# Reordering the end of layer 1: last window's row sums, residual rows and stores on SP, VectorE and TensorE

A Trainium2 kernel in raw Bass, reviewed for correctness before it was run.

## The reference

~~~python
import numpy as np
import jax
import jax.numpy as jnp
def _softmax(x, axis=-1):
    return jax.nn.softmax(x, axis=axis)
def _gelu(x):
    return jax.nn.gelu(x, approximate=True)
def _silu(x):
    return jax.nn.silu(x)
def _sigmoid(x):
    return jax.nn.sigmoid(x)
def _layernorm(x, axis=-1, eps=1e-05):
    m = jnp.mean(x, axis=axis, keepdims=True)
    v = jnp.var(x, axis=axis, keepdims=True)
    return (x - m) / jnp.sqrt(v + eps)
def _scatter_add(tgt, idx, src, axis=0):
    return tgt.at[idx].add(src)
def _segment_sum(src, seg, n):
    return jax.ops.segment_sum(src, seg, n)
kernel_name = 'mk_gps_d1_gnn_r8_fda3bc'
def setup_inputs(seed: int=0):
    np.random.seed(seed)
    _w = jnp.asarray
    def _rec_inputs():
        import jax
        import jax.numpy as jnp
        _gk = jax.random.key(seed)
        x = -0.000124 + 1 * jax.random.normal(jax.random.fold_in(_gk, 1), (6250, 256), jnp.float32)
        src = jax.random.randint(jax.random.fold_in(_gk, 2), (200000,), 0, 6250, jnp.int32)
        dst = jax.random.randint(jax.random.fold_in(_gk, 3), (200000,), 0, 6250, jnp.int32)
        _o = jnp.argsort(dst, stable=True)
        src = src[_o]
        dst = dst[_o]
        edge_weight = jax.random.uniform(jax.random.fold_in(_gk, 12), (200000,), jnp.float32, 0.0, 0.999999)
        return (x, src, dst, edge_weight)
    x, src, dst, edge_weight = _rec_inputs()
    def _L0_gnn_setup():
        import jax, jax.numpy as jnp
        import numpy as np
        N_NODES = 18870
        N_EDGES = 150000
        DIM = 256
        EPS = 1e-05
        def _layer_norm(x, g, b):
            mu = jnp.mean(x, axis=-1, keepdims=True)
            var = jnp.mean(jnp.square(x - mu), axis=-1, keepdims=True)
            return (x - mu) * jax.lax.rsqrt(var + EPS) * g + b
        def _gcn_conv(x, edge_index, edge_weight, W, b):
            n = x.shape[0]
            row, col = (edge_index[0], edge_index[1])
            loop = jnp.arange(n, dtype=row.dtype)
            row = jnp.concatenate([row, loop])
            col = jnp.concatenate([col, loop])
            ew = jnp.concatenate([edge_weight, jnp.ones((n,), dtype=x.dtype)])
            deg = jax.ops.segment_sum(ew, col, num_segments=n)
            dis = jnp.where(deg > 0, jax.lax.rsqrt(jnp.where(deg > 0, deg, 1.0)), 0.0)
            norm = dis[row] * ew * dis[col]
            h = x @ W.T
            msg = h[row] * norm[:, None]
            out = jax.ops.segment_sum(msg, col, num_segments=n)
            return out + b
        def _block(x, edge_index, edge_weight, g, bln, W, b):
            h = _layer_norm(x, g, bln)
            h = _gcn_conv(h, edge_index, edge_weight, W, b)
            h = jax.nn.relu(h)
            return x + h
        key = jax.random.key(seed)
        ks = jax.random.split(key, 8)
        s = 0.05
        return {'x': jax.random.normal(ks[0], (N_NODES, DIM), dtype=jnp.float32), 'edge_index': jax.random.randint(ks[1], (2, N_EDGES), 0, N_NODES, dtype=jnp.int64) if jax.config.jax_enable_x64 else jax.random.randint(ks[1], (2, N_EDGES), 0, N_NODES).astype(jnp.int32), 'edge_weight': jax.random.uniform(ks[2], (N_EDGES,), dtype=jnp.float32), 'ln6_g': jnp.ones((DIM,), jnp.float32), 'ln6_b': jnp.zeros((DIM,), jnp.float32), 'W6': jax.random.normal(ks[3], (DIM, DIM), jnp.float32) * s, 'b6': jnp.zeros((DIM,), jnp.float32), 'ln7_g': jnp.ones((DIM,), jnp.float32), 'ln7_b': jnp.zeros((DIM,), jnp.float32), 'W7': jax.random.normal(ks[4], (DIM, DIM), jnp.float32) * s, 'b7': jnp.zeros((DIM,), jnp.float32), 'Wp': jax.random.normal(ks[5], (DIM, DIM), jnp.float32) * s, 'bp': jnp.zeros((DIM,), jnp.float32)}
    _L0_gnn_all = _L0_gnn_setup()
    _L0_gnn_in = {k: v for k, v in _L0_gnn_all.items() if k in ('ln6_g', 'ln6_b', 'W6', 'b6', 'ln7_g', 'ln7_b', 'W7', 'b7', 'Wp', 'bp')}
    del _L0_gnn_all
    def _L0_mix_setup():
        import jax, jax.numpy as jnp
        import numpy as np
        NHEAD = 8
        ATT_EPS = 1e-06
        LN_EPS = 1e-05
        def _layernorm(x, g, b):
            mu = jnp.mean(x, axis=-1, keepdims=True)
            var = jnp.mean(jnp.square(x - mu), axis=-1, keepdims=True)
            return (x - mu) * jax.lax.rsqrt(var + LN_EPS) * g + b
        key = jax.random.key(seed)
        ks = jax.random.split(key, 7)
        N, L, C = (4, 2048, 256)
        s = 1.0 / np.sqrt(C)
        return {'x': jax.random.normal(ks[0], (N, L, C), jnp.float32), 'Wq': jax.random.normal(ks[1], (C, C), jnp.float32) * s, 'Wk': jax.random.normal(ks[2], (C, C), jnp.float32) * s, 'Wv': jax.random.normal(ks[3], (C, C), jnp.float32) * s, 'Wm': jax.random.normal(ks[4], (C, C), jnp.float32) * s, 'W1': jax.random.normal(ks[5], (2 * C, 2 * C), jnp.float32) * (1.0 / np.sqrt(2 * C)), 'W2': jax.random.normal(ks[6], (2 * C, C), jnp.float32) * (1.0 / np.sqrt(2 * C)), 'g1': jnp.ones((C,), jnp.float32), 'b1': jnp.zeros((C,), jnp.float32), 'g2': jnp.ones((C,), jnp.float32), 'b2': jnp.zeros((C,), jnp.float32)}
    _L0_mix_all = _L0_mix_setup()
    _L0_mix_in = {k: v for k, v in _L0_mix_all.items() if k in ('Wq', 'Wk', 'Wv', 'Wm', 'W1', 'W2', 'g1', 'b1', 'g2', 'b2')}
    del _L0_mix_all
    def _L0_ffn_setup():
        import jax, jax.numpy as jnp
        import numpy as np
        B, S, D, E, H, K = (4, 512, 256, 8, 512, 2)
        key = jax.random.key(seed)
        ks = jax.random.split(key, 6)
        x = jax.random.normal(ks[0], (B, S, D), jnp.float32)
        Wg = jax.random.normal(ks[1], (D, E), jnp.float32) * 0.02
        bg = jnp.zeros((E,), jnp.float32)
        W1 = jax.random.normal(ks[2], (E, D, H), jnp.float32) * 0.02
        b1 = jnp.zeros((E, H), jnp.float32)
        W2 = jax.random.normal(ks[3], (E, H, D), jnp.float32) * 0.02
        b2 = jnp.zeros((E, D), jnp.float32)
        return {'x': x, 'Wg': Wg, 'bg': bg, 'W1': W1, 'b1': b1, 'W2': W2, 'b2': b2}
    _L0_ffn_all = _L0_ffn_setup()
    _L0_ffn_in = {k: v for k, v in _L0_ffn_all.items() if k in ('Wg', 'bg', 'W1', 'b1', 'W2', 'b2')}
    del _L0_ffn_all
    return {'x': x, 'src': src, 'dst': dst, 'edge_weight': edge_weight, 'L0_gnn_ln6_g': _L0_gnn_in['ln6_g'], 'L0_gnn_ln6_b': _L0_gnn_in['ln6_b'], 'L0_gnn_W6': _L0_gnn_in['W6'], 'L0_gnn_b6': _L0_gnn_in['b6'], 'L0_gnn_ln7_g': _L0_gnn_in['ln7_g'], 'L0_gnn_ln7_b': _L0_gnn_in['ln7_b'], 'L0_gnn_W7': _L0_gnn_in['W7'], 'L0_gnn_b7': _L0_gnn_in['b7'], 'L0_gnn_Wp': _L0_gnn_in['Wp'], 'L0_gnn_bp': _L0_gnn_in['bp'], 'L0_mix_Wq': _L0_mix_in['Wq'], 'L0_mix_Wk': _L0_mix_in['Wk'], 'L0_mix_Wv': _L0_mix_in['Wv'], 'L0_mix_Wm': _L0_mix_in['Wm'], 'L0_mix_W1': _L0_mix_in['W1'], 'L0_mix_W2': _L0_mix_in['W2'], 'L0_mix_g1': _L0_mix_in['g1'], 'L0_mix_b1': _L0_mix_in['b1'], 'L0_mix_g2': _L0_mix_in['g2'], 'L0_mix_b2': _L0_mix_in['b2'], 'L0_ffn_Wg': _L0_ffn_in['Wg'], 'L0_ffn_bg': _L0_ffn_in['bg'], 'L0_ffn_W1': _L0_ffn_in['W1'], 'L0_ffn_b1': _L0_ffn_in['b1'], 'L0_ffn_W2': _L0_ffn_in['W2'], 'L0_ffn_b2': _L0_ffn_in['b2']}
def reference(x, src, dst, edge_weight, L0_gnn_ln6_g, L0_gnn_ln6_b, L0_gnn_W6, L0_gnn_b6, L0_gnn_ln7_g, L0_gnn_ln7_b, L0_gnn_W7, L0_gnn_b7, L0_gnn_Wp, L0_gnn_bp, L0_mix_Wq, L0_mix_Wk, L0_mix_Wv, L0_mix_Wm, L0_mix_W1, L0_mix_W2, L0_mix_g1, L0_mix_b1, L0_mix_g2, L0_mix_b2, L0_ffn_Wg, L0_ffn_bg, L0_ffn_W1, L0_ffn_b1, L0_ffn_W2, L0_ffn_b2):
    import jax
    import jax.numpy as jnp
    def _L0_gnn_ref(x, edge_index, edge_weight, ln6_g, ln6_b, W6, b6, ln7_g, ln7_b, W7, b7, Wp, bp):
        import jax, jax.numpy as jnp
        import numpy as np
        N_NODES = 18870
        N_EDGES = 150000
        DIM = 256
        EPS = 1e-05
        def _layer_norm(x, g, b):
            mu = jnp.mean(x, axis=-1, keepdims=True)
            var = jnp.mean(jnp.square(x - mu), axis=-1, keepdims=True)
            return (x - mu) * jax.lax.rsqrt(var + EPS) * g + b
        def _gcn_conv(x, edge_index, edge_weight, W, b):
            n = x.shape[0]
            row, col = (edge_index[0], edge_index[1])
            loop = jnp.arange(n, dtype=row.dtype)
            row = jnp.concatenate([row, loop])
            col = jnp.concatenate([col, loop])
            ew = jnp.concatenate([edge_weight, jnp.ones((n,), dtype=x.dtype)])
            deg = jax.ops.segment_sum(ew, col, num_segments=n)
            dis = jnp.where(deg > 0, jax.lax.rsqrt(jnp.where(deg > 0, deg, 1.0)), 0.0)
            norm = dis[row] * ew * dis[col]
            h = x @ W.T
            msg = h[row] * norm[:, None]
            out = jax.ops.segment_sum(msg, col, num_segments=n)
            return out + b
        def _block(x, edge_index, edge_weight, g, bln, W, b):
            h = _layer_norm(x, g, bln)
            h = _gcn_conv(h, edge_index, edge_weight, W, b)
            h = jax.nn.relu(h)
            return x + h
        x = _block(x, edge_index, edge_weight, ln6_g, ln6_b, W6, b6)
        x = _block(x, edge_index, edge_weight, ln7_g, ln7_b, W7, b7)
        return x @ Wp.T + bp
    def _L0_mix_ref(x, Wq, Wk, Wv, Wm, W1, W2, g1, b1, g2, b2):
        import jax, jax.numpy as jnp
        import numpy as np
        NHEAD = 8
        ATT_EPS = 1e-06
        LN_EPS = 1e-05
        def _layernorm(x, g, b):
            mu = jnp.mean(x, axis=-1, keepdims=True)
            var = jnp.mean(jnp.square(x - mu), axis=-1, keepdims=True)
            return (x - mu) * jax.lax.rsqrt(var + LN_EPS) * g + b
        N, L, C = x.shape
        H = NHEAD
        D = C // H
        q = (x @ Wq).reshape(N, L, H, D)
        k = (x @ Wk).reshape(N, L, H, D)
        v = (x @ Wv).reshape(N, L, H, D)
        Q = jax.nn.elu(q) + 1.0
        K = jax.nn.elu(k) + 1.0
        v = v / L
        KV = jnp.einsum('nshd,nshv->nhdv', K, v)
        Z = 1.0 / (jnp.einsum('nlhd,nhd->nlh', Q, K.sum(axis=1)) + ATT_EPS)
        msg = jnp.einsum('nlhd,nhdv,nlh->nlhv', Q, KV, Z) * L
        msg = msg.reshape(N, L, C) @ Wm
        msg = _layernorm(msg, g1, b1)
        h = jnp.concatenate([x, msg], axis=-1) @ W1
        h = jax.nn.relu(h) @ W2
        msg = _layernorm(h, g2, b2)
        return x + msg
    def _L0_ffn_ref(x, Wg, bg, W1, b1, W2, b2):
        import jax, jax.numpy as jnp
        import numpy as np
        B, S, D, E, H, K = (4, 512, 256, 8, 512, 2)
        Bv, Sv, Dv = x.shape
        gate_scores = x @ Wg + bg
        _, idx = jax.lax.top_k(gate_scores, K)
        mask = jax.nn.one_hot(idx, E, dtype=x.dtype).sum(axis=-2)
        xf = x.reshape(-1, Dv)
        mf = mask.reshape(-1, E)
        h = jax.nn.gelu(jnp.einsum('td,edh->teh', xf, W1) + b1[None], approximate=False)
        y = jnp.einsum('teh,ehd->ted', h, W2) + b2[None]
        out = jnp.einsum('ted,te->td', y, mf)
        return out.reshape(Bv, Sv, Dv)
    edge_index = jnp.stack([src, dst])
    xn = _layernorm(x, axis=-1)
    x = x + _L0_gnn_ref(xn, edge_index, edge_weight, L0_gnn_ln6_g, L0_gnn_ln6_b, L0_gnn_W6, L0_gnn_b6, L0_gnn_ln7_g, L0_gnn_ln7_b, L0_gnn_W7, L0_gnn_b7, L0_gnn_Wp, L0_gnn_bp) + _L0_mix_ref(xn[None], L0_mix_Wq, L0_mix_Wk, L0_mix_Wv, L0_mix_Wm, L0_mix_W1, L0_mix_W2, L0_mix_g1, L0_mix_b1, L0_mix_g2, L0_mix_b2)[0]
    x = x + _L0_ffn_ref(_layernorm(x, axis=-1)[None], L0_ffn_Wg, L0_ffn_bg, L0_ffn_W1, L0_ffn_b1, L0_ffn_W2, L0_ffn_b2)[0]
    return x
_drawn_inputs = setup_inputs
def setup_inputs(seed=0):
    import zlib
    import numpy as np
    out = dict(_drawn_inputs(seed))
    spreads = {'L0_gnn_ln6_g': (1.0, 0.6),
     'L0_gnn_ln6_b': (0.0, 0.32),
     'L0_gnn_b6': (0.0, 0.314),
     'L0_gnn_ln7_g': (1.0, 0.6),
     'L0_gnn_ln7_b': (0.0, 0.38),
     'L0_gnn_b7': (0.0, 0.321),
     'L0_gnn_bp': (0.0, 0.1),
     'L0_mix_g1': (1.0, 0.2),
     'L0_mix_b1': (0.0, 0.1),
     'L0_mix_g2': (1.0, 0.2),
     'L0_mix_b2': (0.0, 0.1),
     'L0_ffn_bg': (0.0, 0.1),
     'L0_ffn_b1': (0.0, 0.548),
     'L0_ffn_b2': (0.0, 0.1)}
    factors = {}
    for name, (base, spread) in spreads.items():
        noise = np.random.default_rng([zlib.crc32(name.encode()), seed]).standard_normal(out[name].shape)
        drawn = base * np.exp(spread * noise) if base else spread * noise
        out[name] = jnp.asarray(drawn.astype(out[name].dtype))
    for name, factor in factors.items():
        out[name] = (out[name] * factor).astype(out[name].dtype)
    return out
~~~

## The kernel before

This version passed the check below.

Parts that the change does not touch are left out, as marked.

~~~python
from contextlib import ExitStack
import numpy as np
import concourse.bass as bass
from concourse import mybir
ALU = mybir.AluOpType
ACT = mybir.ActivationFunctionType
AX = mybir.AxisListType
F32 = mybir.dt.float32
I32 = mybir.dt.int32
BF16 = mybir.dt.bfloat16
F16 = mybir.dt.float16
P = 128
N_NODES, N_EDGES, D = 6250, 200000, 256
KB = D // P
W = -(-N_NODES // P)
NCH = -(-N_EDGES // P)
U = 4
PIECES = 8
PARTS_L1 = 4
CH = 32
SIDE = 2
USES = CH + 2 * SIDE
GROUPS = USES // U
LAST_CH = NCH - CH * (W - 1)
LAST_USES = LAST_CH + SIDE
SLOTS = CH
S_SLOTS = 18
STASH, STASH_AT = 3, 10
STAGES = 8
NSTASH = STASH * W
EARLY_STASH = 2 * STAGES
BEFORE_ROWS = (104, 111, 118, 125, 134, 134, 140, 140)
SELF_FIRST = 4
DEG = USES
PACK = 4
FRONT = 8
NCOL = -(-(NCH + 1) // 8) * 8
NO_EDGES = NCH
SEGS = 2 * W
OVER_MAX = SEGS * NCOL
OVER_LINKS = 10
OVER_BLOCK, OVER_INDEX, OVER_SPREAD, OVER_SUM = 5, 7, 9, 10
RB = -(-NCH // P)
assert CH * W >= NCH and 0 < LAST_CH <= CH and USES % U == 0 and USES % S_SLOTS == 0 and SIDE <= FRONT
DCOL = NCOL + 2 * FRONT
EDGE_LINKS = 4
HEADS, HD = 8, 32
HPB = P // HD
NE, HID = 8, 512
HBLK = HID // P
EW_COLS = NE * (KB * HID + HBLK * D)
EW_STEP = -(-EW_COLS // W // 8) * 8
Z_UP, W_UP, H_UP = 1024.0, 1024.0, 256.0
HALVES = ((0, 0), (0, 1), (1, 0))
EPS = 1e-5
ATT_EPS = 1e-6
Q, QN = 4, P // 4
PARTS = 3
XG = 7
X_FIRST = 3
CUTS = (0, 4 * XG, 6 * XG, W)
H_DVE = CUTS[2] - XG
SCALE_FROM = 34
RSQRT_BITS = 0x5F3759DF
NEWTON = 3
PREP = 2 + Q + 9
LN_LINKS = 5 + 3 * NEWTON
L1_LINKS = 3 * LN_LINKS + 6
L1_FIRST = 4
FIRST_LOADS, LATER_LOADS = 6, 14
LATE = NE // 2
N_CONSTS = 30
TURN = 6
ROOT_LINKS = 9 + 3 * NEWTON
# ... lines 75 to 82 left out
def gps_kernel(nc, x, src_cols, dst_cols, ew_cols, dst_rows, vecs, W6T, W7T, WpT, Wq, Wk, Wv, Wm, W1, W2,
               ln_cols, mix_cols, Wg, bg, eW, eb1, eb2, out):
    with ExitStack() as ctx:
        def sb(name, shape, dt=F32):
            return ctx.enter_context(nc.sbuf_tensor(name, shape, dt))
        sems = {}
        class Sems:
            def __getitem__(self, name):
                if name not in sems:
                    sems[name] = ctx.enter_context(nc.semaphore(name))
# ... lines 93 to 95 left out
        h1_d = nc.dram_tensor("h1_d", [(W + 2) * P, D], F32).ap()
        h2_d = nc.dram_tensor("h2_d", [(W + 2) * P, D], F32).ap()
        x1_d = nc.dram_tensor("x1_d", [(W + 1) * P, D], F32).ap()
        r_d = nc.dram_tensor("r_d", [(W + 1) * P, D], F32).ap()
        self1_d = nc.dram_tensor("self1_d", [(W + 2) * P, D], F32).ap()
        stash_d = nc.dram_tensor("stash_d", [NSTASH * P, D], F32).ap()
        slo_d = nc.dram_tensor("slo_d", [NSTASH, P], F32).ap()
        self2_d = nc.dram_tensor("self2_d", [(W + 2) * P, D], F32).ap()
        def rows(table, block):
            return table[bass.ds(block * P, P), :]
        ident = sb("ident", [P, P])
# ... lines 107 to 166 left out
        bank = [ctx.enter_context(nc.psum_tensor(f"bank{i}", [P, 512], F32)) for i in range(8)]
# ... lines 168 to 175 left out
        def col(ap, shape):
            return ap.to_broadcast(shape)
        flat_gs = gs[:, :, :].rearrange("p a b -> p (a b)")
        flat_ss = ss[:, :, :].rearrange("p a b -> p (a b)")
        stage = [a[:, :] for a in (*t_a, *t_c, xn_keep)] + [a[:, :, :].rearrange("p k n -> p (k n)") for a in (mT, nT, zT)]
        touch = [flat_ss[:, i * W * RB:(i + 1) * W * RB].rearrange("p (w b) -> p w b", w=W) for i in range(3)]
        assert 3 * W * RB <= S_SLOTS * P
        dst_i = dst_f[:, :].bitcast(I32)
        xh = experts[:, 0:W * D].rearrange("p (t d) -> p t d", t=W)
        class Carve:
            def __init__(self, flat, at, end):
                self.flat, self.at, self.end = flat, at, end
            def take(self, n, dt=F32):
                words = n if dt == F32 else -(-n // 2)
                piece = self.flat[:, self.at:self.at + words]
                self.at += words
                assert self.at <= self.end
                return piece if dt == F32 else piece.bitcast(dt)
        ffn_room = Carve(w1[:, :, :].rearrange("p k n -> p (k n)"), 0, 2 * KB * HID)
        hT = [hT0]
# ... lines 196 to 223 left out
        def deg_bank(b):
            return bank[4 * b][:, 0:PARTS * Q * PACK]
        own_q, own_n = dst_q[:, FRONT:FRONT + NCOL], dst_n[:, FRONT:FRONT + NCOL]
        ew_bf = [ew_parts[:, a, FRONT:FRONT + NCOL] for a in range(PARTS)]
        ew_rest = flat_ss[:, 0:NCOL]
        block = ctx.enter_context(nc.Block())
        def expert_of(w, k):
            return (w, k + LATE) if k < NE - LATE else (w + 1, k - (NE - LATE))
        (AT_STEP, AT_SEG, AT_HIGH) = range(3)
        (CELL_COUNT, CELL_SEG, CELL_BLOCK) = range(3)
        OVER_TABLES = 4
        def over_count(eng):
            return eng.value_load(over_cell[0:1, CELL_COUNT:CELL_COUNT + 1], min_val=1, max_val=OVER_MAX)
        def over_step(turn, n, t, step):
            ahead = 1 + (turn - 1) * OVER_LINKS if turn else 0
            return n * (turn * OVER_LINKS) + t * OVER_LINKS + (ahead + 1 + step)
        def stashed(layer, n):
            return layer == 0 and STASH_AT <= n < STASH_AT + STASH
        def staged(k):
            return len(range(k, NSTASH, STAGES))
        def chunk_turn(layer, w, n):
            if STASH_AT <= n < STASH_AT + STASH:
                return w
            return (staged(n) if n < STAGES else 0) + layer * (W if n < LAST_CH else W - 1) + w
        @block.sync
        def _(sp):
# ... lines 250 to 261 left out
            def stash_rows(i):
                sp.wait_ge(s[f"main_in{i % STAGES}"], 16 * (i // STAGES + 1))
                sp.dma_start(rows(stash_d, i), stage[i % STAGES]).then_inc(s[f"stage_out{i % STAGES // 2}"], 16)
            def low_ids(row):
                sp.dma_start(slo[:, :], slo_d[bass.ds(row * STASH, STASH), :].rearrange("j p -> (j p)").unsqueeze(0)
# ... lines 267 to 287 left out
            for table, b in ((h1_d, 0), (h1_d, W + 1), (h2_d, W + 1), (self1_d, W + 1), (self2_d, W + 1), (x1_d, W),
                             (r_d, 0)):
                sp.dma_start(rows(table, b), zero_tile[:, :]).then_inc(s["blank_out"], 16)
            for i, (t, a) in enumerate(((wp, WpT), (wq, Wq), (wv, Wv), (wm, Wm), (w2, W2))):
                weight(t, a, s["later_in"])
# ... lines 293 to 328 left out
            stash_load(0)
            sp.dma_start(u1[:, :], rows(x, 0)).then_inc(s["row_in"], 16)
            def over(turn, table):
                n = over_count(sp)
# ... lines 333 to 340 left out
                    sp.wait_ge(s["over_out"], (base + t) * 16 + 16)
                    sp.sem_inc(s["gate"], 1)
            sp.wait_ge(s["self1_out"], 16 * (W // XG + 1))
            over(1, self1_d)
            sp.dma_start(hself[:, :], rows(self1_d, 1)).then_inc(s["self_in"], 16)
            def window1(w, first=False, last=False):
                before, here, after, piece = w * P - P, w * P, (w + 1) * P, w * EW_STEP
                if not isinstance(w, int):
                    before, here, after, piece = (sp.snap(v) for v in (before, here, after, piece))
                sp.wait_ge(s["ew_low"], w)
                sp.dma_start(ew_in[:, :], eW[:, bass.ds(piece, EW_STEP)]).then_inc(s["experts_in"], 16)
                if not first:
                    sp.wait_ge(s["acc_read"], w)
                    sp.dma_start(hself[:, :], self1_d[bass.ds(after, P), :]).then_inc(s["self_in"], 16)
                if not last:
                    sp.wait_ge(s["look_ps"], w + 1)
                    low_ids(w + 1 if isinstance(w, int) else sp.snap(w + 1))
                if not first:
                    sp.wait_ge(s["x1_done"], w)
                    sp.dma_start(x1_d[bass.ds(before, P), :], u5[:, :]).then_inc(s["x1_out"], 16)
                sp.dma_start(u2[:, :], x[bass.ds(here, P), :]).then_inc(s["other_in"], 16)
                if not last:
                    sp.wait_ge(s["xn1_tp"], w + 1)
                    sp.wait_ge(s["xn_kept"], w + 1)
                    sp.dma_start(u1[:, :], x[bass.ds(after, P), :]).then_inc(s["row_in"], 16)
                    sp.wait_ge(s["main_used"], w * USES + (STASH_AT + STASH + SIDE + S_SLOTS))
                    stash_load(w + 1 if isinstance(w, int) else sp.snap(w + 1))
                sp.wait_ge(s["h2_done"], w + 1)
                sp.dma_start(h2_d[bass.ds(here, P), :], u4[:, :]).then_inc(s["h2_out"], 16)
                sp.dma_start(self2_d[bass.ds(here, P), :], u4[:, :]).then_inc(s["h2_out"], 16)
                if not first:
                    sp.wait_ge(s["r_done"], w)
                    sp.dma_start(r_d[bass.ds(here, P), :], u6[:, :]).then_inc(s["r_out"], 16)
            window1(0, first=True)
            with sp.Fori(1, W - 1) as w:
                window1(w)
            window1(W - 1, last=True)
            sp.wait_ge(s["h2_done"], W + 1)
            sp.dma_start(rows(h2_d, W), u4[:, :]).then_inc(s["h2_out"], 16)
            sp.dma_start(rows(self2_d, W), u4[:, :]).then_inc(s["h2_out"], 16)
            sp.wait_ge(s["x1_done"], W)
            sp.dma_start(rows(x1_d, W - 1), u5[:, :]).then_inc(s["x1_out"], 16)
            sp.wait_ge(s["h2_out"], 32 * (W + 1))
            sp.sem_inc(s["table"], 1)
            sp.dma_start(u2[:, :], rows(r_d, 0)).then_inc(s["other_in"], 16)
            sp.wait_ge(s["x1_out"], 16 * W)
            sp.wait_ge(s["xn1_tp"], W)
            sp.wait_ge(s["xn_kept"], W)
            sp.dma_start(u1[:, :], rows(x1_d, 0)).then_inc(s["row_in"], 16)
            over(2, self2_d)
            sp.wait_ge(s["self_in"], 16 * W)
            sp.wait_ge(s["acc_read"], W)
            sp.dma_start(hself[:, :], rows(self2_d, 1)).then_inc(s["self_in"], 16)
            sp.wait_ge(s["r_done"], W)
            sp.dma_start(rows(r_d, W), u6[:, :]).then_inc(s["r_out"], 16)
            sp.wait_ge(s["r_out"], 16 * W)
            def out_tile(w):
                sp.wait_ge(s["facc"], (NE + 1) * (w + 1))
                sp.dma_start(rows(out, w), u8[:, :]).then_inc(s["out_stored"], 16)
            def r_tile(w):
                sp.wait_ge(s["x3_done"], w)
                sp.dma_start(u2[:, :], rows(r_d, w)).then_inc(s["other_in"], 16)
            def block2(w, first=False):
                here, nxt, nxt2 = w * P, (w + 1) * P, (w + 2) * P
                if not isinstance(w, int):
                    here, nxt, nxt2 = (sp.snap(v) for v in (here, nxt, nxt2))
                if not first:
                    sp.wait_ge(s["x3_done"], w)
                    sp.dma_start(u2[:, :], r_d[bass.ds(here, P), :]).then_inc(s["other_in"], 16)
                sp.wait_ge(s["facc"], (NE + 1) * (w + 1))
                sp.dma_start(out[bass.ds(here, P), :], u8[:, :]).then_inc(s["out_stored"], 16)
                sp.wait_ge(s["acc_read"], W + w + 1)
                sp.dma_start(hself[:, :], self2_d[bass.ds(nxt2, P), :]).then_inc(s["self_in"], 16)
                sp.wait_ge(s["x2_done"], w + 2)
                sp.dma_start(u1[:, :], x1_d[bass.ds(nxt, P), :]).then_inc(s["row_in"], 16)
# ... lines 416 to 425 left out
        def _(pool):
# ... lines 427 to 468 left out
            const(pool.affine_select(out=headmask[:, :], in_=headmask[:, :], compare_op=ALU.is_ge, fill=0.0,
                                     base=HD - 1, pattern=[[HD, HPB]], channel_multiplier=-1))
            assert n == N_CONSTS
            def stash(i):
                c = i // STASH * CH + STASH_AT + i % STASH
# ... lines 474 to 489 left out
            def gathers(layer, table):
                pool.wait_ge(s["table"], layer + 1)
                over(layer + 1, table)
                for c in range(NCH):
# ... lines 494 to 496 left out
                    if n >= CH - SIDE:
                        pool.wait_ge(s["main_used"], g * USES + (n - (CH - SIDE)) + 1 + S_SLOTS)
                    elif g:
                        pool.wait_ge(s["main_used"], (g - 1) * USES + n + SIDE + 1 + S_SLOTS)
                    pool.indirect_dma_start(
                        gs[:, n, :], None, table[:, :],
# ... lines 503 to 508 left out
        def _(act):
# ... lines 510 to 586 left out
            act.wait_ge(s["kv_acc"], W)
            act.copy(u6[:, :], wide(6)).then_inc(s["kxT_set"], 1)
            def next_h(w):
                act.wait_ge(s["z1_tp"], w + 1)
# ... lines 591 to 624 left out
            def norm_turned(m):
                act.wait_ge(s["mn_tp"], m + 1)
                act.copy(nT[:, :, :], half(5)).then_inc(s["mnT_set"], 1)
            def window1(w, first=False, last=False):
                act.wait_ge(s["xn1_tp"], w + 1)
                act.copy(xT[:, :, :], half(5)).then_inc(s["xn1T_set"], 1)
# ... lines 631 to 721 left out
        def _(dve):
# ... lines 723 to 1000 left out
            first, second = -(-CUTS[1] // TURN), -(-CUTS[2] // TURN)
            assert TURN * first <= CUTS[1] + 2 and TURN * second <= CUTS[2] + 2
            with dve.Fori(0, first) as p:
                tiles(p)
# ... lines 1005 to 1007 left out
            tiles(second, 1)
            assert TURN * (second + 1) == W - 1
            def row_scaled(t):
                dve.tensor_scalar(xh[:, t, 0:D - 1], xh[:, t, 0:D - 1], coef[:, 0, t:t + 1], coef[:, 1, t:t + 1],
# ... lines 1012 to 1057 left out
            stash_values(0)
            def scatter_group(v, k, at, uses=USES):
                if k * U >= uses:
                    return
                dve.wait_ge(s["main_used"], v + k * U + U)
                for u in range(k * U, min(k * U + U, uses)):
                    c = bass.ds(at + (FRONT + u - SIDE), 1)
                    m = dve.tensor_scalar(ss[:, u % S_SLOTS, :], iw[:, :], dst_all[:, c], ew_all[:, c], ALU.is_equal, ALU.mult)
                m.then_inc(s["main_set"], U if k * U + U < uses else USES - k * U)
            def set_window(layer, w, node_w):
                dve.tensor_scalar(iw[:, :], iota_p[:, :], win_first[:, bass.ds(node_w, 1)], None,
# ... lines 1069 to 1072 left out
            for k in range(4):
                scatter_group(0, k, 0)
            over_rows(1)
            over_first(2)
            def acc_rows(m):
                dve.wait_ge(s["main_used"], (m + 1) * USES + S_SLOTS)
                dve.wait_ge(s["self_set"], m + 1)
                dve.scalar_tensor_tensor(out=t_b[1][:, :], in0=acc, scalar=dis[:, bass.ds(m + 1, 1)], in1=hself[:, :],
                                         op0=ALU.mult, op1=ALU.add).then_inc(s["acc_read"], 1)
            def x1_rows(m):
                dve.wait_ge(s["h6_ps"], m + 1)
# ... lines 1084 to 1088 left out
            def z1_rows(tc, m):
                dve.wait_ge(s["x1_done"], m + 1)
                dve.wait_ge(s["z1_tp"], m + 1)
                layer_norm(dve, tc, (u5[:, :], u3[:, :]), keep=D - 1)[0].then_inc(s["z1_done"], 1)
            def norm_rows(tc, m):
                dve.wait_ge(s["m_ps"], m + 1)
                dve.wait_ge(s["mn_tp"], m)
                layer_norm(dve, tc, (wide(4), u7[:, :]))[0].then_inc(s["mn_done"], 1)
            def rest_rows(tc, m):
                dve.wait_ge(s["y1_ps"], m + 1)
                tc.link(layer_norm(dve, tc, (wide(2), t_c[1][:, :]))[0])
                tc.link(dve.tensor_tensor(t_c[1][:, :], t_c[1][:, :], vec[:, 3, :], ALU.mult))
                dve.wait_ge(s["r_out"], 16 * m)
                dve.tensor_tensor(u6[:, :], t_c[1][:, :], t_c[0][:, :], ALU.add).then_inc(s["r_done"], 1)
            def window1(w, first=False, last=False):
                tc = Chain(dve, s["dve_links"], ch.n if first else ch.n + L1_FIRST, L1_LINKS, 0 if first else w - 1)
                v, v_next = w * USES, (w + 1) * USES
                at, at_next = (w * CH, 0) if last else (dve.snap(w * CH), dve.snap(w * CH + CH))
                uses = LAST_USES if last else USES
                if not first:
                    acc_rows(w - 1)
                    scatter_group(v, 1, at, uses)
                    scatter_group(v, 2, at, uses)
                    norm_rows(tc, w - 1)
                dve.wait_ge(s["q_ps"], w + 1)
                dve.tensor_scalar(t_a[0][:, :], wide(2), 0.0, None, ALU.min).then_inc(s["q_min"], 1)
                if not first:
                    scatter_group(v, 3, at, uses)
                    x1_rows(w - 1)
                scatter_group(v, 4, at, uses)
                dve.wait_ge(s["q_exp"], w + 1)
                dve.wait_ge(s["nd_ps"], w)
                dve.scalar_tensor_tensor(out=t_b[0][:, :], in0=wide(2), scalar=0.0, in1=t_a[1][:, :],
                                         op0=ALU.max, op1=ALU.add).then_inc(s["q_done"], 1)
                if not first:
                    z1_rows(tc, w - 1)
                scatter_group(v, 5, at, uses)
                if not last:
                    stash_ids(w + 1)
                piece = bass.ds(w * EW_STEP, EW_STEP)
                dve.wait_ge(s["ew_high"], w + 1)
                dve.scalar_tensor_tensor(out=ew_part[1][:, piece], in0=ew_in[:, :], scalar=W_UP,
                                         in1=ew_part[0][:, piece], op0=ALU.mult,
                                         op1=ALU.subtract).then_inc(s["ew_low"], 1)
                dve.wait_ge(s["nd_ps"], w + 1)
                nd = half(3, P + HPB)
                tc.link(dve.tensor_scalar(zden[:, :, :], nd[:, :, P:P + HPB], ATT_EPS, None, ALU.add))
                tc.link(dve.reciprocal(zrec[:, :, :], zden[:, :, :]))
                dve.wait_ge(s["msg_tp"], w)
                for kb in range(KB):
                    m = dve.tensor_tensor(
                        u8[:, kb * P:(kb + 1) * P].rearrange("p (h d) -> p h d", h=HPB),
                        nd[:, kb, 0:P].rearrange("p (h d) -> p h d", h=HPB),
                        zrec[:, kb, :].unsqueeze(2).to_broadcast([P, HPB, HD]), ALU.mult)
                m.then_inc(s["msg_done"], 1)
                scatter_group(v, 6, at, uses)
                if not last:
                    stash_values(w + 1)
                scatter_group(v, 7, at, uses)
                scatter_group(v, 8, at, uses)
                if not first:
                    rest_rows(tc, w - 1)
                dve.wait_ge(s["other_in"], 16 * (w + 1))
                dve.wait_ge(s["xn_kept"], w + 1)
                dve.wait_ge(s["r_done"], w)
                tc.link(dve.tensor_tensor(t_c[0][:, :], xn_keep[:, :], u2[:, :], ALU.add))
                tc.link(dve.tensor_tensor(t_c[0][:, :], t_c[0][:, :], vec[:, 5, :], ALU.add))
                dve.wait_ge(s["main_set"], v + USES)
                set_window(0, w + 1, w + 1)
                scatter_group(v_next, 0, at_next)
                assert tc.n == (L1_FIRST if first else L1_LINKS), tc.n
            window1(0, first=True)
            with dve.Fori(1, W - 1) as w:
                window1(w)
            window1(W - 1, last=True)
            tc = Chain(dve, s["dve_links"], ch.n + L1_FIRST, L1_LINKS, W - 1)
            acc_rows(W - 1)
            scatter_group(W * USES, 1, 0)
            x1_rows(W - 1)
            z1_rows(tc, W - 1)
            scatter_group(W * USES, 2, 0)
            scatter_group(W * USES, 3, 0)
            norm_rows(tc, W - 1)
            over_rows(2)
            rest_rows(tc, W - 1)
            assert L1_FIRST + (W - 1) * L1_LINKS + tc.n == W * L1_LINKS, tc.n
            dve.wait_ge(s["x1_out"], 16 * W)
            dve.wait_ge(s["h2_out"], 32 * (W + 1))
            dve.wait_ge(s["z1_tp"], W + 1)
            dve.wait_ge(s["h7_ps"], W + 1)
            dve.memset(u3[:, :], 0.0).then_inc(s["x2_done"], 1)
            dve.memset(u8[:, :], 0.0).then_inc(s["prep_set"], 1)
            dve.memset(mask_c[:, :], 0.0).then_inc(s["prep_set"], 1)
            for part in nT_part:
                dve.memset(part[:, :, :], 0.0).then_inc(s["prep_set"], 1)
            dve.wait_ge(s["prep_set"], PREP + 4)
            dve.sem_inc(s["zc_set"], 1)
            dve.sem_inc(s["h_low"], LATE)
            dve.sem_inc(s["facc"], LATE + 1)
            def add_expert(w, e):
                dve.wait_ge(s["y_ps"], NE * w + e + 1 + 2)
                dve.wait_ge(s["facc"], (NE + 1) * w + 1 + e)
                dve.scalar_tensor_tensor(out=u8[:, :], in0=wide((7, 5)[e % 2]), scalar=mask_c[:, e:e + 1], in1=u8[:, :],
                                         op0=ALU.mult, op1=ALU.add).then_inc(s["facc"], 1)
            def hidden_low(w, e):
                dve.wait_ge(s["h_high"], NE * w + e + 1)
                dve.scalar_tensor_tensor(out=hT_part[e % 2][1][:, :, :], in0=hid[e % 2], scalar=H_UP,
                                         in1=hT_part[e % 2][0][:, :, :], op0=ALU.mult,
                                         op1=ALU.subtract).then_inc(s["h_low"], 1)
            def window2(w, msgs=True, epilogue=True, last=False):
                if msgs:
                    v, v_next = (W + w) * USES, (W + w + 1) * USES
                    at, at_next = (w * CH, None) if last else (dve.snap(w * CH), dve.snap(w * CH + CH))
                    uses = LAST_USES if last else USES
                tc = Chain(dve, s["dve_links"], ch.n + W * L1_LINKS, LN_LINKS + 5, w)
                for k in range(PIECES if epilogue else NE - LATE):
                    if k == NE - LATE:
# ... lines 1206 to 1212 left out
                    if msgs and k + 4 < GROUPS:
                        scatter_group(v, k + 4, at, uses)
                    if msgs and k == 3:
                        dve.wait_ge(s["self_in"], 16 * (W + w + 1))
                        dve.scalar_tensor_tensor(out=hself[:, :], in0=hself[:, :], scalar=dis[:, bass.ds(w + 1, 1)],
                                                 in1=vec[:, 1, :], op0=ALU.mult, op1=ALU.add).then_inc(s["self_set"], 1)
                    if msgs and not last and k == 5:
                        dve.wait_ge(s["main_set"], v + USES)
                        set_window(1, w + 1, w + 1)
                        scatter_group(v_next, 0, at_next)
                    if msgs and not last and k == 6:
                        scatter_group(v_next, 1, at_next)
                    if msgs and not last and k == 7:
                        scatter_group(v_next, 2, at_next)
                    if epilogue and k == 1:
                        dve.wait_ge(s["p_ps"], w + 1)
# ... lines 1229 to 1253 left out
                if epilogue:
                    assert tc.n == tc.per, tc.n
                ends = NE if epilogue else NE - LATE
                hidden_low(*expert_of(w, ends - 1))
                add_expert(*expert_of(w, ends - 2))
                if msgs:
                    dve.wait_ge(s["main_used"], v + USES + S_SLOTS)
                    dve.wait_ge(s["self_set"], W + w + 1)
                    dve.scalar_tensor_tensor(out=u7[:, :], in0=acc, scalar=dis[:, bass.ds(w + 1, 1)], in1=hself[:, :],
                                             op0=ALU.mult, op1=ALU.add).then_inc(s["acc_read"], 1)
                    if not last:
                        scatter_group(v_next, 3, at_next)
                    dve.wait_ge(s["acc_read"], W + w + 1)
                    dve.wait_ge(s["row_in"], 16 * (W + w + 1))
                    dve.wait_ge(s["x2_tp"], w + 1)
# ... lines 1269 to 1277 left out
        def _(pe):
# ... lines 1279 to 1285 left out
            def mm(out_ap, lhsT, rhs, first, last, **kw):
                return pe.matmul(out_ap, lhsT, rhs, start=first, stop=last, **kw)
            pe.wait_ge(s["prep_set"], 2 + Q + 3)
            pe.transpose(bank[0][:, 0:P], slo_own[:, 0:P], ident[:, :])
# ... lines 1290 to 1353 left out
            def over(turn):
                n = over_count(pe)
                with pe.Fori(0, n, 1) as t:
# ... lines 1357 to 1362 left out
                    m.then_inc(s["over_used"], 1)
                return n
            def over_done(turn, n):
                pe.wait_ge(s["over_links"], over_step(turn, n, n, 0))
# ... lines 1367 to 1380 left out
            with pe.Fori(CUTS[1] // TURN + 1, CUTS[2] // TURN) as p:
                tiles(p)
            assert (CUTS[2] // TURN + 1) * TURN == W - 1
            tiles(CUTS[2] // TURN)
            degrees_fold(len(CUTS) - 2)
# ... lines 1386 to 1391 left out
            for k in range(KB):
                for i in range(KB):
                    m = mm(half(3)[:, k, :], (u5, u6)[i][:, k * P:(k + 1) * P], wv[:, i, k * P:(k + 1) * P], i == 0, i == KB - 1)
            m.then_inc(s["deg_fold"], 1)
            def messages(layer, w, k, uses=USES):
                pe.wait_ge(s["main_set"], (layer * W + w) * USES + (k * U + U))
                for u in range(k * U, min(k * U + U, uses)):
                    ahead, n = divmod(u - SIDE, CH)
# ... lines 1400 to 1403 left out
                    m = mm(acc, ss[:, u % S_SLOTS, :], gs[:, n, :], u == 0, True, skip_group_check=True)
                    m.then_inc(s["main_used"], 1 if u + 1 < uses else USES - u)
            pe.wait_ge(s["kvx_set"], 1)
            def next_h_turn(w):
                pe.wait_ge(s["z1_done"], w + 1)
                flip(1, u3, s["z1_tp"])
            def next_h(w):
                pe.wait_ge(s["z1T_set"], w + 1)
                by_rows(7, zT, w7, s["h7_ps"])
            def sums_turn(m):
                pe.wait_ge(s["z1T_set"], m + 1)
                flip(1, t_b[1], s["y_tp"])
            def sums_rows(m):
                pe.wait_ge(s["yT_set"], m + 1)
                pe.wait_ge(s["h2_done"], m + 1)
# ... lines 1419 to 1431 left out
            def hidden_part(m, first):
                for j in range(HBLK):
                    for i in range(KB):
                        ins = mm(bank[6][:, j * P:(j + 1) * P], w1[:, i if first else KB + i, j * P:(j + 1) * P],
                                 (xT if first else nT)[:, i, :], first and i == 0 and j == 0, True, skip_group_check=True)
                return ins
            def norm_turn(m):
                pe.wait_ge(s["mn_done"], m + 1)
                flip(5, u7, s["mn_tp"])
            def norm_rows(m):
                pe.wait_ge(s["mnT_set"], m + 1)
                hidden_part(m, False).then_inc(s["hh_ps"], 1)
            def rest_rows(m):
                pe.wait_ge(s["hr_done"], HBLK * (m + 1))
                pe.wait_ge(s["q_done"], m + 2 if not isinstance(m, int) or m < W - 1 else W)
# ... lines 1447 to 1449 left out
            def window1(w, first=False, last=False):
                uses = LAST_USES if last else USES
                pe.wait_ge(s["acc_read"], w)
                if not first:
                    sums_turn(w - 1)
                for d in range(PARTS_L1):
                    messages(0, w, 2 * d, uses)
                    if d == 0 and not first:
                        sums_rows(w - 1)
                    messages(0, w, 2 * d + 1, uses)
                    if d == PARTS_L1 - 1 and not last:
                        messages(0, w, GROUPS - 1, uses)
                    if d == 0:
                        pe.wait_ge(s["xn1T_set"], w + 1)
                        if not first:
                            pe.wait_ge(s["r_done"], w - 1)
                        for j in range(KB):
                            for i in range(KB):
                                m = mm(half(2)[:, j, :], wq[:, i, j * P:(j + 1) * P], xT[:, i, :], i == 0, i == KB - 1)
                        m.then_inc(s["q_ps"], 1)
                        if not first:
                            norm_turn(w - 1)
                    if d == 1:
                        if not first:
                            norm_rows(w - 1)
                        pe.wait_ge(s["q_done"], w + 1)
                        pe.wait_ge(s["msg_done"], w)
                        for j in range(KB):
                            m = mm(half(3, P + HPB)[:, j, :], t_b[0][:, j * P:(j + 1) * P], kvx[:, j, :], True, True)
                        m.then_inc(s["nd_ps"], 1)
                    if d == 2:
                        next_h_turn(w)
                        pe.wait_ge(s["msg_done"], w + 1)
                        if not first:
                            pe.wait_ge(s["mnT_set"], w)
                        flip(5, u8, s["msg_tp"])
                        if not first:
                            rest_rows(w - 1)
                        if not last:
                            pe.wait_ge(s["mn_done"], w)
                            lookup(w + 1)
                    if d == 3:
                        next_h(w)
                        pe.wait_ge(s["msgT_set"], w + 1)
                        pe.wait_ge(s["mn_done"], w)
                        if not last:
                            pe.wait_ge(s["vals_done"], w + 2)
                        by_rows(4, mT, wm, s["m_ps"])
                        pe.wait_ge(s["hr_done"], HBLK * w)
                        hidden_part(w, True)
                        if not last:
                            pe.wait_ge(s["xn_set"], w + 2)
                            flip(5, u1, s["xn1_tp"])
            window1(0, first=True)
            with pe.Fori(1, W - 1) as w:
                window1(w)
            window1(W - 1, last=True)
            pe.wait_ge(s["acc_read"], W)
            sums_turn(W - 1)
            sums_rows(W - 1)
            next_h_turn(W)
            next_h(W)
            norm_turn(W - 1)
            norm_rows(W - 1)
            n = over(2)
            messages(1, 0, 0)
            over_done(2, n)
            rest_rows(W - 1)
            pe.sem_inc(s["y_ps"], 2 + LATE)
            pe.sem_inc(s["hid_ps"], LATE)
            pe.wait_ge(s["ew_low"], W)
            pe.wait_ge(s["h2_done"], W + 1)
            def hidden(w, e):
                pe.wait_ge(s["zc_set"], w + 1)
                pe.wait_ge(s["h_low"], NE * w + (e - 1))
                for j in range(HBLK):
                    for i in range(KB):
                        for a, b in HALVES:
                            m = mm(bank[(6, 2)[e % 2]][:, j * P:(j + 1) * P], ew1[a][:, e, i, j * P:(j + 1) * P],
                                   nT_part[b][:, i, :], i == 0 and (a, b) == HALVES[0],
                                   i == KB - 1 and (a, b) == HALVES[-1])
                m.then_inc(s["hid_ps"], 1)
            def expert_out(w, e):
                pe.wait_ge(s["h_low"], NE * w + e + 1)
                pe.wait_ge(s["facc"], (NE + 1) * w + (e if e >= 2 else e - 1))
                for i in range(HBLK):
                    for b, a in HALVES:
                        m = mm(wide((7, 5)[e % 2]), hT_part[e % 2][b][:, i, :], ew2[a][:, e, i, :],
                               i == 0 and (b, a) == HALVES[0], i == HBLK - 1 and (b, a) == HALVES[-1])
                m.then_inc(s["y_ps"], 1)
            def window2(w, msgs=True, epilogue=True, first=False, last=False):
                uses = LAST_USES if last else USES
                if msgs:
                    pe.wait_ge(s["acc_read"], W + w)
                slots = NE if epilogue else NE - LATE
                for k in range(slots):
                    if msgs and k < 7 and not (first and k == 0):
                        messages(1, w, k, uses)
# ... lines 1548 to 1585 left out
def kernel(**inputs):
# ... lines 1587 to 1590 left out
    def columns(e, **kw):
        return np.ascontiguousarray(np.pad(e, (0, NCOL * P - N_EDGES), **kw).reshape(NCOL, P).T)
    whole = np.pad(dst, (0, NCH * P - N_EDGES), mode="edge")
    dst_rows = np.pad(whole, (0, (RB - NCH // P) * P * P - NCH % P * P), constant_values=-1)
    dst_rows = np.ascontiguousarray(dst_rows.reshape(RB, P, P).transpose(1, 0, 2))
    def col(v):
        return np.ascontiguousarray(v.reshape(-1, P).T)
    g, m, f = "L0_gnn_", "L0_mix_", "L0_ffn_"
    experts = np.concatenate([a[f + n].reshape(NE, -1, P, c).transpose(2, 0, 1, 3).reshape(P, -1)
# ... lines 1600 to 1615 left out
    args = [nc.dram_tensor(f"in_{n}", v.shape, mybir.dt.from_np(v.dtype), kind="ExternalInput").ap()
            for n, v in arrays.items()]
    out = nc.dram_tensor("out", ((W + 2) * P, D), F32, kind="ExternalOutput").ap()
    gps_kernel(nc, *args, out)
    r = run_bass_kernel_spmd(nc, [{f"in_{n}": v for n, v in arrays.items()}], core_ids=[0])
    return r.results[0]["out"][2 * P:2 * P + N_NODES]
~~~

## The change

The change shortens the path from the last layer-1 window to the first layer-2 gather. TensorE turns and multiplies the last accumulated rows inside window W-1. VectorE goes from `acc_rows(W - 1)` through `next_window` to `x1_rows` and `z1_rows`, postponing `rest_rows(W - 2)` and the residual sum, now split out as `both_rows`. SP stores row block W-1 of `r_d` only after it has released `table`, so the gathers are not held back by the mixer branch.

~~~diff
--- before.py
+++ after.py
@@ -367,9 +367,9 @@
                     stash_load(w + 1 if isinstance(w, int) else sp.snap(w + 1))
                 sp.wait_ge(s["h2_done"], w + 1)
                 sp.dma_start(h2_d[bass.ds(here, P), :], u4[:, :]).then_inc(s["h2_out"], 16)
                 sp.dma_start(self2_d[bass.ds(here, P), :], u4[:, :]).then_inc(s["h2_out"], 16)
-                if not first:
+                if not first and not last:
                     sp.wait_ge(s["r_done"], w)
                     sp.dma_start(r_d[bass.ds(here, P), :], u6[:, :]).then_inc(s["r_out"], 16)
             window1(0, first=True)
             with sp.Fori(1, W - 1) as w:
@@ -381,8 +381,10 @@
             sp.wait_ge(s["x1_done"], W)
             sp.dma_start(rows(x1_d, W - 1), u5[:, :]).then_inc(s["x1_out"], 16)
             sp.wait_ge(s["h2_out"], 32 * (W + 1))
             sp.sem_inc(s["table"], 1)
+            sp.wait_ge(s["r_done"], W - 1)
+            sp.dma_start(rows(r_d, W - 1), u6[:, :]).then_inc(s["r_out"], 16)
             sp.dma_start(u2[:, :], rows(r_d, 0)).then_inc(s["other_in"], 16)
             sp.wait_ge(s["x1_out"], 16 * W)
             sp.wait_ge(s["xn1_tp"], W)
             sp.wait_ge(s["xn_kept"], W)
@@ -1145,34 +1147,42 @@
                 if not last:
                     stash_values(w + 1)
                 scatter_group(v, 7, at, uses)
                 scatter_group(v, 8, at, uses)
+                if last:
+                    return tc
                 if not first:
                     rest_rows(tc, w - 1)
+                both_rows(tc, w)
+                next_window(w, v, v_next, at_next)
+                assert tc.n == (L1_FIRST if first else L1_LINKS), tc.n
+            def both_rows(tc, w):
                 dve.wait_ge(s["other_in"], 16 * (w + 1))
                 dve.wait_ge(s["xn_kept"], w + 1)
                 dve.wait_ge(s["r_done"], w)
                 tc.link(dve.tensor_tensor(t_c[0][:, :], xn_keep[:, :], u2[:, :], ALU.add))
                 tc.link(dve.tensor_tensor(t_c[0][:, :], t_c[0][:, :], vec[:, 5, :], ALU.add))
+            def next_window(w, v, v_next, at_next):
                 dve.wait_ge(s["main_set"], v + USES)
                 set_window(0, w + 1, w + 1)
                 scatter_group(v_next, 0, at_next)
-                assert tc.n == (L1_FIRST if first else L1_LINKS), tc.n
             window1(0, first=True)
             with dve.Fori(1, W - 1) as w:
                 window1(w)
-            window1(W - 1, last=True)
-            tc = Chain(dve, s["dve_links"], ch.n + L1_FIRST, L1_LINKS, W - 1)
+            tc = window1(W - 1, last=True)
             acc_rows(W - 1)
-            scatter_group(W * USES, 1, 0)
+            next_window(W - 1, (W - 1) * USES, W * USES, 0)
             x1_rows(W - 1)
             z1_rows(tc, W - 1)
+            scatter_group(W * USES, 1, 0)
+            norm_rows(tc, W - 1)
+            rest_rows(tc, W - 2)
+            both_rows(tc, W - 1)
             scatter_group(W * USES, 2, 0)
             scatter_group(W * USES, 3, 0)
-            norm_rows(tc, W - 1)
             over_rows(2)
             rest_rows(tc, W - 1)
-            assert L1_FIRST + (W - 1) * L1_LINKS + tc.n == W * L1_LINKS, tc.n
+            assert L1_FIRST + (W - 2) * L1_LINKS + tc.n == W * L1_LINKS, tc.n
             dve.wait_ge(s["x1_out"], 16 * W)
             dve.wait_ge(s["h2_out"], 32 * (W + 1))
             dve.wait_ge(s["z1_tp"], W + 1)
             dve.wait_ge(s["h7_ps"], W + 1)
@@ -1489,13 +1499,18 @@
                             pe.wait_ge(s["mn_done"], w)
                             lookup(w + 1)
                     if d == 3:
                         next_h(w)
+                        if last:
+                            pe.wait_ge(s["acc_read"], W)
+                            sums_turn(W - 1)
                         pe.wait_ge(s["msgT_set"], w + 1)
                         pe.wait_ge(s["mn_done"], w)
                         if not last:
                             pe.wait_ge(s["vals_done"], w + 2)
                         by_rows(4, mT, wm, s["m_ps"])
+                        if last:
+                            sums_rows(W - 1)
                         pe.wait_ge(s["hr_done"], HBLK * w)
                         hidden_part(w, True)
                         if not last:
                             pe.wait_ge(s["xn_set"], w + 2)
@@ -1503,18 +1518,16 @@
             window1(0, first=True)
             with pe.Fori(1, W - 1) as w:
                 window1(w)
             window1(W - 1, last=True)
-            pe.wait_ge(s["acc_read"], W)
-            sums_turn(W - 1)
-            sums_rows(W - 1)
             next_h_turn(W)
             next_h(W)
             norm_turn(W - 1)
             norm_rows(W - 1)
             n = over(2)
             messages(1, 0, 0)
             over_done(2, n)
+            pe.wait_ge(s["r_done"], W - 1)
             rest_rows(W - 1)
             pe.sem_inc(s["y_ps"], 2 + LATE)
             pe.sem_inc(s["hid_ps"], LATE)
             pe.wait_ge(s["ew_low"], W)
~~~

## The check

The check is the build for the chip, then a run in the instruction-level simulator with its race detector on. The run must end, and the outputs must be finite and agree with the reference within bounds. The ways it can end:

A. it passes
B. a data race: two accesses to the same memory (SBUF, PSUM or DRAM) that nothing orders, a PSUM bank conflict among them
C. a semaphore race: a wait that different increments can meet, or an increment or clear that is not ordered with a wait and can change what the wait sees
D. deadlock or hang: instructions wait on each other for ever, whether the build finds the cycle, the simulator stops, or the run times out
E. NaN or inf turns up in an output or on the way
F. wrong values: finite, but they differ from the reference by more than the check allows
G. a read of memory that was never written or still holds another tile's data, or an access out of bounds
H. the build refuses the kernel: no space, an operand or instruction that the hardware rules do not allow, or a check of the builder such as low-precision accumulation
I. the chip stops the program with an error

## The review, before the run

Sizes: W = 49, USES = 36, LAST_CH = 27, LAST_USES = 29.

**`u2`, the least trusted place.** In window W-1, SP loads `x` rows into `u2`, which brings `other_in` to 16·W. Their only visible layer-1 reader is `both_rows(tc, W - 1)`, with `xn_keep[:, :], u2[:, :]`. SP later overwrites the tile with `sp.dma_start(u2[:, :], rows(r_d, 0))`.

Before the change, VectorE did that read at the end of `window1(W - 1)`, ahead of `x1_rows(W - 1)`. SP's `sp.wait_ge(s["x1_done"], W)` therefore covered the read.

Now the VectorE order is `x1_rows(W-1)`, `z1_rows(W-1)`, `norm_rows(W-1)`, `rest_rows(W-2)`, `both_rows(W-1)`. SP's guards before the overwrite each reach back only this far:
- `x1_done` ≥ 49 reaches `x1_rows(W-1)`, before the read.
- `h2_done` ≥ 50 and `h2_out` ≥ 1600 come through `z1_done` from `z1_rows(W-1)`, before the read.
- The new `r_done` ≥ 48 is met by the last instruction of `rest_rows(W-2)`, immediately before `both_rows`.

No guard covers the `u2` read. Once `r_done` reaches 48, SP may issue the `r_d` store and then the `u2` load while VectorE starts `xn_keep + u2`. The waits on `xn1_tp`, `xn_kept` and `x1_out` stand after that load and would not cover the read anyway. DMA latency may let the read finish first, but nothing enforces that.

The move also touches `other_in`. VectorE's wait for 16·W now sits in the moved `both_rows`, so that wait no longer proves to SP that load W landed before it issues load W+1 on the same semaphore. The DMA page of the Trainium skill says same-queue DMAs do not order their writes and that in-flight transfers should not share a semaphore. The memory conflict should be reported at the second load's write, before its completion count, so a data race is more likely than a semaphore report.

**`u6` and `r_out`: safe.** Windows 1 to W-2 give 47 stores and the moved store makes 48. `rest_rows(W-1)` waits for `16 * m` = 16·48 before rewriting `u6`. SP needs nothing from that later `rest_rows` before issuing the store.

**Bank 2: safe.** `y1` of W-2 now stays there longer. The added TensorE wait `r_done, W - 1` orders VectorE's read before `rest_rows(W-1)` writes the bank.

**Banks 1 and 7: safe as far as shown.** `sums_turn(W-1)` waits for `z1T_set` ≥ W and `acc_read` ≥ W. `sums_rows(W-1)` waits for `yT_set` and `h2_done`. `next_h(W)` follows `z1_rows(W-1)`, which follows the `h6` read in `x1_rows`. ScalarE's `yT` tile is in omitted lines.

**Deadlock: none found.** TensorE waits for `acc_read` ≥ W only after message group 7, which is the last nonempty group for 29 uses. VectorE reaches `acc_rows` after its scatters without needing anything later from TensorE. ScalarE's omitted tail should match the old order: message copy, then `yT`, then the next turn.

**Scatter slots: safe.** `next_window` still waits for `main_set` ≥ v+USES before changing `iw`. `scatter_group` still checks `main_used`.

**Links: safe.** The combined chain holds L1_LINKS + (L1_LINKS − 4) links. This satisfies `L1_FIRST + (W - 2) * L1_LINKS + tc.n == W * L1_LINKS`.

**`t_c[0]`, `t_c[1]`, `u7`: safe.** VectorE reads the old `t_c[0]` in `rest_rows(W-2)` before `both_rows` rewrites it. `norm_rows` waits for `mn_tp` before reusing `u7`.

**Shapes and numerics:** unchanged; the same operations run in a different order.

Chances: A 4%, B 74%, C 13%, D 4%, E 0%, F 2%, G 1%, H 2%, I 0%.
Forecast: B.

## The result

The version failed with a data race.

~~~text
RaceCondition: Single-core race (core 0)
WRITE(u2) without proper synchronization with prior op READ(u2) which is DVE instruction #5583, but this WRITE is only synchronized with DVE instructions through #5582. The current op is SDMA packets on HWDGE queue of SP (qSPDynamicHW) engines 0,1,2,3,4,5,6,7,8,9,10,11,12,13,14,15 (#696 on engine 0).
Prior Instruction I-16551 : DVE TensorTensor wait:S[r_done]>=48 out=[dt.float32@t_c0_set:[[256, 128], [1, 256]]] in=[dt.float32@xn_keep_set:[[256, 128], [1, 256]], dt.float32@u2_set:[[256, 128], [1, 256]]] op=AluOpType.add  update:S[dve_links]++1
Current Instruction I-578 :  SP DMACopy out=[dt.float32@u2_set:[[256, 128], [1, 256]]] in=[dt.float32@r_d_set:[[256, 128], [1, 256]]] queue=qSPDynamicHW mode=Copy oob_is_err=True cce_op=AluOpType.bypass single_packet=False ant_dge_precooked=True  update:S[other_in]+=16
~~~

## The repair

A later version passed the same check. Against the failing version:

~~~diff
--- before.py
+++ after.py
@@ -378,28 +378,28 @@
             sp.wait_ge(s["h2_done"], W + 1)
             sp.dma_start(rows(h2_d, W), u4[:, :]).then_inc(s["h2_out"], 16)
             sp.dma_start(rows(self2_d, W), u4[:, :]).then_inc(s["h2_out"], 16)
             sp.wait_ge(s["x1_done"], W)
             sp.dma_start(rows(x1_d, W - 1), u5[:, :]).then_inc(s["x1_out"], 16)
             sp.wait_ge(s["h2_out"], 32 * (W + 1))
             sp.sem_inc(s["table"], 1)
             sp.wait_ge(s["r_done"], W - 1)
             sp.dma_start(rows(r_d, W - 1), u6[:, :]).then_inc(s["r_out"], 16)
-            sp.dma_start(u2[:, :], rows(r_d, 0)).then_inc(s["other_in"], 16)
             sp.wait_ge(s["x1_out"], 16 * W)
             sp.wait_ge(s["xn1_tp"], W)
             sp.wait_ge(s["xn_kept"], W)
             sp.dma_start(u1[:, :], rows(x1_d, 0)).then_inc(s["row_in"], 16)
             over(2, self2_d)
             sp.wait_ge(s["self_in"], 16 * W)
             sp.wait_ge(s["acc_read"], W)
             sp.dma_start(hself[:, :], rows(self2_d, 1)).then_inc(s["self_in"], 16)
             sp.wait_ge(s["r_done"], W)
+            sp.dma_start(u2[:, :], rows(r_d, 0)).then_inc(s["other_in"], 16)
             sp.dma_start(rows(r_d, W), u6[:, :]).then_inc(s["r_out"], 16)
             sp.wait_ge(s["r_out"], 16 * W)
             def out_tile(w):
                 sp.wait_ge(s["facc"], (NE + 1) * (w + 1))
                 sp.dma_start(rows(out, w), u8[:, :]).then_inc(s["out_stored"], 16)
             def r_tile(w):
                 sp.wait_ge(s["x3_done"], w)
                 sp.dma_start(u2[:, :], rows(r_d, w)).then_inc(s["other_in"], 16)
             def block2(w, first=False):
~~~

## Which parts matter

Each of these was run through the same check:

- only the part of the repair at lines 387 to 387 (from `sp.dma_start(u2[:, :], rows(r_d, 0)).then_inc(s["other_in"], 16)`) of the failing version: deadlocked ("DeadlockException: Deadlock detected! / simulate(): machine quiescent with 6 timeline(s) still parked — deadlock: /   core 0 I-14006: parked on SemWait { wait: SyncWait { sync_type: semaphore, id: 222, ant_name: Some("z3_tp"), wait_mode: sem_ge_reg, wait_value: None, wait_reg: Some("Activation_tmp_13956") }, receive_overhead_ns: 4 }")
- only the part of the repair at lines 397 to 397 (from `sp.dma_start(rows(r_d, W), u6[:, :]).then_inc(s["r_out"], 16)`) of the failing version: failed with a data race, as before

## Why

`u2` is loaded by SP and read by VectorE. In the last layer-1 window (w = W-1 = 48) SP loads the `x` rows into it, and `both_rows(tc, W - 1)` reads them in `xn_keep[:, :], u2[:, :]`. SP then refills it with `sp.dma_start(u2[:, :], rows(r_d, 0))`.

In the passing version that read stood at the end of `window1(W - 1)`, ahead of `x1_rows(W - 1)`. SP's `sp.wait_ge(s["x1_done"], W)` therefore implied that the read was over. No SP wait ahead of the refill named the read; `x1_done` covered it through VectorE's program order.

The change moved the read, with `rest_rows(W-2)` still just ahead of it, behind `x1_rows(W-1)`, `z1_rows(W-1)` and `norm_rows(W-1)`, and gave the refill no guard that reaches past the read. The strongest guard ahead of it is the new `sp.wait_ge(s["r_done"], W - 1)`, which asks for 48. The last add of `rest_rows(W-2)` brings `r_done` to 48, and the read of `u2` is the next VectorE compute instruction.

The message fits this exactly. The write "is only synchronized with DVE instructions through #5582", and the read is #5583. That read carries `wait:S[r_done]>=48`, takes `xn_keep_set` and `u2_set`, and writes `t_c0_set`, so it is the first add of `both_rows(W-1)`. The writer is the SP copy from `r_d` that raises `other_in`.

The repair moves the refill below `sp.wait_ge(s["r_done"], W)`. The 49th increment comes from the last add of `rest_rows(tc, W - 1)`. That add follows `both_rows` on VectorE and reads the `t_c[0]` that `both_rows` wrote, so the read of `u2` must be complete.

This cures the fault: the wait now covers the reader. It also orders the two loads that count on `other_in`, because `both_rows` waits for 16·W before that point.

The parts agree.
- **Insertion without deletion** still races, because the early refill remains.
- **Deletion without insertion** takes one refill away and deadlocks. SP's later refills in `r_tile` and `block2` stand behind `x3_done`. Layer 2 presumably lacks its first `r_d` block, so `x3_done` cannot advance. The printed waiter is parked on `z3_tp`, and the lines that raise it are left out, so the rest of that chain is not settled.

Both halves are one move, and every line of the repair belongs to it. The store `rows(r_d, W)` is only the neighbour of the insertion. The reordered TensorE work, the `r_d` store of block W-1 and the new TensorE wait needed no change to pass.

The evidence does not settle whether the checker would also have objected to the two `u2` loads against each other. The printed message names one conflict. The cost in time of the later refill is not shown either.

## On a chip

It could do harm: the overview page of the Trainium skill says engines run independently, ordered only by semaphores, so the refill may overwrite `u2` before or during the add, and the last block would then take rows of `r_d` block 0, which SP fills from `zero_tile`, in place of `x`, with no error. The window is probably narrow, because a DMA takes a while to deliver its first byte. No chip run is shown, and the simulator lists the read as the prior operation, so no wrong value was seen.

## The review in hindsight

The review forecast B and named the conflicting pair. The deciding step was to set VectorE's new order beside each of SP's guards and note how far each reaches. It found that `r_done` ≥ 48 is met "by the last instruction of `rest_rows(W-2)`, immediately before `both_rows`". The tool's #5582 and #5583 are that same one-instruction gap.

It also saw why the older version had been safe: `x1_done` used to lie behind the read.

Its second concern, the two loads on `other_in`, is neither confirmed nor refuted by the printed message. The report names only the VectorE read, and the repair happens to order the loads as well. The prediction that the memory conflict would be reported before any semaphore complaint held. No real flaw shows in the parts the run tested.

## What to carry to other kernels

When work is moved later on one engine, list every buffer it reads. For each one, find the wait that lets another engine or a DMA overwrite it, because a wait on an unrelated counter may have protected the buffer only through the old program order. Check which instruction supplies the increment that the wait needs: a count met just before the reader does not protect that read. When a load is moved to cure this, check that the wait ahead of it gets its increment from the last read or from work ordered after that read, and that the load is still issued as often as its consumers count on; here deleting the load without reinserting it deadlocked.
